# A change to a kernel

A Trainium2 kernel in raw Bass. Each change is traced through the code before it is run; then its result is given, and at the end why.

## The inputs

From the reference program:

~~~python
kernel_name = 'mk_adaln_attn_ffn_d4_seqx_r8_e0e7a2'
~~~

The reference program's inputs, by name, type and shape:

~~~text
x: float32 [2, 512, 128]
cond_64: float32 [2, 64]
fside_16xSxS_0: float32 [16, 512, 512]
mask_BxS_bf1: bool [2, 512]
mask_BxS_bk0: bool [2, 512]
L0_cond_g_norm: float32 [128]
L0_cond_Wq: float32 [128, 1024]
L0_cond_Wkv: float32 [128, 128]
L0_cond_q_scale: float32 [64]
L0_cond_k_scale: float32 [64]
L0_cond_null_attn_bias: float32 [16]
L0_cond_w0: float32 [1, 128]
L0_cond_b0: float32 [128]
L0_cond_g0: float32 [128]
L0_cond_w1: float32 [128, 128]
L0_cond_b1: float32 [128]
L0_cond_g1: float32 [128]
L0_cond_w2: float32 [128, 16]
L0_cond_b2: float32 [16]
L0_cond_Wout: float32 [1024, 128]
L0_cond_g_out: float32 [128]
L0_attn_Wq: float32 [128, 128]
L0_attn_Wk: float32 [128, 128]
L0_attn_Wv: float32 [128, 128]
L0_attn_Wo: float32 [128, 128]
L0_attn_rel: float32 [16, 129]
L0_attn_ln_gamma: float32 [128]
L0_attn_ln_beta: float32 [128]
L0_cond2_g_in: float32 [128]
L0_cond2_null_attn_bias: float32 [16]
L0_cond2_Wq: float32 [128, 1024]
L0_cond2_Wkv: float32 [128, 128]
L0_cond2_Wo: float32 [1024, 128]
L0_cond2_g_out: float32 [128]
L0_ffn_gate_weight: float32 [8, 128]
L0_ffn_gate_up_proj: float32 [8, 256, 128]
L0_ffn_down_proj: float32 [8, 128, 128]
L0_ffn_similarity_matrix: float32 [8, 8]
L1_cond_wt: float32 [8, 128]
L1_cond_wg: float32 [8, 64]
L1_cond_w_gate: float32 [8, 128, 64]
L1_cond_w_up: float32 [8, 128, 64]
L1_cond_w_down: float32 [8, 64, 128]
L1_cond_sw_gate: float32 [128, 128]
L1_cond_sw_up: float32 [128, 128]
L1_cond_sw_down: float32 [128, 128]
L1_attn_w_qkv: float32 [128, 384]
L1_attn_proj_matrix: float32 [16, 8, 32]
L1_attn_w_out: float32 [128, 128]
L1_attn_b_out: float32 [128]
L1_cond2_g_in: float32 [128]
L1_cond2_null_attn_bias: float32 [16]
L1_cond2_Wq: float32 [128, 1024]
L1_cond2_Wkv: float32 [128, 128]
L1_cond2_Wo: float32 [1024, 128]
L1_cond2_g_out: float32 [128]
L1_ffn_W1: float32 [128, 512]
L1_ffn_b1: float32 [512]
L1_ffn_quantum_phases: float32 [512]
L1_ffn_quantum_weights_real: float32 [512]
L1_ffn_quantum_weights_imag: float32 [512]
L1_ffn_W2: float32 [512, 128]
L1_ffn_b2: float32 [128]
L2_cond_wt: float32 [8, 128]
L2_cond_wg: float32 [8, 64]
L2_cond_w_gate: float32 [8, 128, 64]
L2_cond_w_up: float32 [8, 128, 64]
L2_cond_w_down: float32 [8, 64, 128]
L2_cond_sw_gate: float32 [128, 128]
L2_cond_sw_up: float32 [128, 128]
L2_cond_sw_down: float32 [128, 128]
L2_attn_Wq: float32 [128, 128]
L2_attn_bq: float32 [128]
L2_attn_Wk: float32 [128, 16]
L2_attn_bk: float32 [16]
L2_attn_Wv: float32 [128, 16]
L2_attn_bv: float32 [16]
L2_attn_Wo: float32 [128, 128]
L2_attn_bo: float32 [128]
L2_cond2_wt: float32 [8, 128]
L2_cond2_wg: float32 [8, 64]
L2_cond2_w_gate: float32 [8, 128, 64]
L2_cond2_w_up: float32 [8, 128, 64]
L2_cond2_w_down: float32 [8, 64, 128]
L2_cond2_sw_gate: float32 [128, 128]
L2_cond2_sw_up: float32 [128, 128]
L2_cond2_sw_down: float32 [128, 128]
L2_ffn_Wr: float32 [8, 128]
L2_ffn_br: float32 [8]
L2_ffn_W1: float32 [8, 512, 128]
L2_ffn_b1: float32 [8, 512]
L2_ffn_W2: float32 [8, 128, 512]
L2_ffn_b2: float32 [8, 128]
L3_cond_wt: float32 [8, 128]
L3_cond_wg: float32 [8, 64]
L3_cond_w_gate: float32 [8, 128, 64]
L3_cond_w_up: float32 [8, 128, 64]
L3_cond_w_down: float32 [8, 64, 128]
L3_cond_sw_gate: float32 [128, 128]
L3_cond_sw_up: float32 [128, 128]
L3_cond_sw_down: float32 [128, 128]
L3_attn_Wq: float32 [4, 128, 128]
L3_attn_Wk: float32 [4, 128, 128]
L3_attn_Wv: float32 [4, 128, 128]
L3_attn_Wo: float32 [4, 128, 128]
L3_attn_bo: float32 [4, 128]
L3_attn_ln1_g: float32 [4, 128]
L3_attn_ln1_b: float32 [4, 128]
L3_attn_W1: float32 [4, 128, 512]
L3_attn_b1: float32 [4, 512]
L3_attn_W2: float32 [4, 512, 128]
L3_attn_b2: float32 [4, 128]
L3_attn_ln2_g: float32 [4, 128]
L3_attn_ln2_b: float32 [4, 128]
L3_cond2_g_norm: float32 [128]
L3_cond2_Wq: float32 [128, 1024]
L3_cond2_Wkv: float32 [128, 128]
L3_cond2_q_scale: float32 [64]
L3_cond2_k_scale: float32 [64]
L3_cond2_null_attn_bias: float32 [16]
L3_cond2_w0: float32 [1, 128]
L3_cond2_b0: float32 [128]
L3_cond2_g0: float32 [128]
L3_cond2_w1: float32 [128, 128]
L3_cond2_b1: float32 [128]
L3_cond2_g1: float32 [128]
L3_cond2_w2: float32 [128, 16]
L3_cond2_b2: float32 [16]
L3_cond2_Wout: float32 [1024, 128]
L3_cond2_g_out: float32 [128]
L3_ffn_router_w: float32 [128, 8]
L3_ffn_router_b: float32 [8]
L3_ffn_w1: float32 [8, 128, 512]
L3_ffn_b1: float32 [8, 512]
L3_ffn_w2: float32 [8, 512, 128]
L3_ffn_b2: float32 [8, 128]
~~~

## The kernel

This version passes the check below. Parts that the changes do not touch are left out, as marked.

~~~python
from contextlib import ExitStack
import concourse.bass as bass
from concourse import mybir
F32 = mybir.dt.float32
BF16 = mybir.dt.bfloat16
I32 = mybir.dt.int32
U8 = mybir.dt.uint8
ALU = mybir.AluOpType
ACT = mybir.ActivationFunctionType
AX = mybir.AxisListType
P = 128
B, N, D = 2, 512, 128
TOK = B * N
NT = TOK // P
TPB = N // P
HEADS = 16
DH = 64
# ... lines 18 to 25 left out
        self.eng, self.sem, self.n = eng, sem, 0
# ... lines 27 to 33 left out
class Stage:
# ... lines 35 to 37 left out
    def sb(self, name, shape, dt=F32):
        return self.ctx.enter_context(self.nc.sbuf_tensor(f"{self.name}_{name}", shape, dt))
    def ps(self, name, shape, dt=F32):
        return self.ctx.enter_context(self.nc.psum_tensor(f"{self.name}_{name}", shape, dt))
    def sem(self, name):
        s = self.nc.alloc_semaphore(f"{self.name}_{name}")
        self.sems.append(s)
        return s
# ... lines 46 to 49 left out
    def wait_ahead(self, sp, ahead):
        if ahead:
            sp.wait_ge(self.ahead_in, 16 * len(ahead))
# ... lines 53 to 65 left out
def dram_view(ap, offset, pattern):
    return bass.AP(tensor=ap.tensor, offset=offset, ap=pattern)
# ... lines 68 to 77 left out
def layer_norm(nc, name, src, dst, gain, shift=None, dst_cols=None, ident=None, tiles=NT, silu=False, ahead=()):
    only_cols = dst is None
    with Stage(nc, name) as st:
# ... lines 81 to 95 left out
        def _(sp):
# ... lines 97 to 103 left out
            st.wait_ahead(sp, ahead)
# ... lines 105 to 195 left out
def add_columns(nc, name, cols, rows, ident, add=True):
# ... lines 197 to 215 left out
def shared_kv(nc, name, xn_cols, wkv, null_kv, kT, k_null, v_rows, v_null, ident, k_gain=None, q_gain=None):
    with Stage(nc, name) as st:
# ... lines 218 to 270 left out
        def _(dve):
# ... lines 272 to 277 left out
            link(dve.tensor_copy(v_rows[:, :, :], kv[:, :, DH:2 * DH]), wait=False)
# ... lines 279 to 309 left out
def plain_queries(nc, name, x_cols, w, qT, groups, scale=1.0):
# ... lines 311 to 335 left out
def unit_queries(nc, name, xn_cols, wq, scale, rq, qT, ident):
    W = TPB * HEADS
    with Stage(nc, name) as st:
# ... lines 339 to 345 left out
        q_ready, q_read, sq_ready, sq_read, nrm_ready, root_ready, chain, scaled, turned_ready, t_dve, t_act = (
# ... lines 347 to 350 left out
        def _(pe):
            def turn(t):
                pe.wait_ge(scaled, t + 1)
                if t >= 2:
                    pe.wait_ge(t_dve, t - 1)
                    pe.wait_ge(t_act, t - 1)
# ... lines 357 to 370 left out
        def _(act):
# ... lines 372 to 374 left out
            for t in range(NT):
# ... lines 376 to 379 left out
                act.activation(raw[:, t, :], q[:, t % 2, :], ACT.Copy).then_inc(q_read, 1)
# ... lines 381 to 383 left out
            for t in range(NT):
                act.wait_ge(turned_ready, t + 1)
                act.activation(qT[:, 4:8, t * P:(t + 1) * P], turned[:, t % 2, 1, :].rearrange("p (h q) -> p h q", q=P),
                               ACT.Copy).then_inc(t_act, 1)
        @block.vector
        def _(dve):
# ... lines 390 to 407 left out
            def scale_rows(t):
                x = raw[:, t, :].rearrange("p (h d) -> p h d", h=HEADS)
                dve.wait_ge(q_read, t + 1)
                dve.tensor_tensor(x, x, rq[:, t, :].unsqueeze(2).to_broadcast([P, HEADS, DH]), ALU.mult)\
                    .then_inc(scaled, 1)
            def copy_turned(t):
                dve.wait_ge(turned_ready, t + 1)
                dve.tensor_copy(qT[:, 0:4, t * P:(t + 1) * P],
                                turned[:, t % 2, 0, :].rearrange("p (h q) -> p h q", q=P)).then_inc(t_dve, 1)
# ... lines 417 to 429 left out
            for t in range(TPB, NT):
                scale_rows(t)
                copy_turned(t - 2)
            copy_turned(NT - 2)
            copy_turned(NT - 1)
TILES = (3, 0, 2, 1)
BIG = 3.0e38
class TurnTable:
    def __init__(self, steps):
        self.place, self.engine, self.count, self.freed = {}, {}, {}, []
        self.done = [{"dve": 0, "act": 0}]
        for i in range(steps + TPB):
            if 2 <= i < steps + 2:
# ... lines 443 to 450 stand in the diff
        self.place[block], self.engine[block], self.count[block] = len(self.freed), engine, now[engine]
        self.freed.append((engine, now[engine]))
        self.done.append(now)
    def copied(self, s):
        last = max(self.place[s, qt, heads[0]] for qt in range(TPB) for heads in head_groups(qt))
# ... lines 456 to 462 stand in the diff
    UNITS = PAIRS * B
    STEPS = UNITS * TPB
    turns = TurnTable(STEPS)
    with Stage(nc, name) as st:
        bias = st.sb("bias", [P, 4, TPB, N]) if side is not None else None
        S = st.sb("S", [P, 2, TPB, 2, N + 1])
        PT = st.sb("PT", [P, 2, 2, TPB, N])
# ... lines 470 to 483 stand in the diff
        block = st.block()
        def unit(s):
            return s // B, s % B
        def rows(pair, h):
            first = span * ((2 * pair + h) % per)
            return slice(first, first + span)
        def group(pair):
            return 2 * pair // per
        def step(i):
            return i // TPB, TILES[i % TPB]
# ... lines 494 to 509 stand in the diff
            def causal(pair):
                for h in range(2):
                    pool.wait_ge(bias_in[pair % 2 * 2 + h], 16 * TPB * (pair // 2 + 1))
                    diagonal = bias[:, pair % 2 * 2 + h, :, N - P:N]
                    pool.affine_select(out=diagonal, in_=diagonal, compare_op=ALU.is_ge, fill=NEG, base=0,
                                       pattern=[[0, TPB], [-1, P]], channel_multiplier=1).then_inc(bias_ready, 1)
            def null_column(s):
                pair, b = unit(s)
                if s >= 2:
                    pool.wait_ge(probs, 2 * TPB * (s - 1))
                    pool.wait_ge(weighed, s - 1)
                pool.tensor_copy(S[:, s % 2, :, :, 0], nnull[:, b * TPB:(b + 1) * TPB, 2 * pair:2 * pair + 2])\
# ... lines 522 to 535 stand in the diff
            if null:
# ... lines 537 to 543 stand in the diff
                        null_column(s + 2)
                if side is not None and s % B == B - 1 and s // B + 2 < PAIRS:
                    causal(s // B + 2)
        @block.tensor
        def _(pe):
            def scores(i):
                s, qt = step(i)
                pair, b = unit(s)
                n = (qt + 1) * P
                if i >= 2:
                    pe.wait_ge(negated, 2 * (i - 1))
                if mask is not None:
                    for h in range(2):
                        pe.matmul(psS[:, i % 2 * 2 + h, 0:n], C.sel[rows(pair, h), :],
                                  mask[rows(pair, h), b * N:b * N + n], start=True, stop=False, skip_group_check=True)
                for h in range(2):
                    r = rows(pair, h)
                    keys = kT[r, b * N:b * N + n] if len(kT.shape) == 2 else kT[r, group(pair), b * N:b * N + n]
                    pe.matmul(psS[:, i % 2 * 2 + h, 0:n], qT[r, group(pair), b * N + qt * P:b * N + (qt + 1) * P],
                              keys, start=mask is None, stop=True, skip_group_check=True,
                              tile_position=(r.start, 0)).then_inc(s_out, 1)
            def bank(block):
                n = turns.place[block]
                if n >= 3:
                    engine, count = turns.freed[n - 3]
                    pe.wait_ge(t_in[engine], count)
                return n % 3
            def turn(i):
                s, qt = step(i)
                pe.wait_ge(probs, 2 * i + 2)
                for heads in head_groups(qt):
                    k, col = bank((s, qt, heads[0])), 0
                    for h in heads:
                        for kb in range(qt + 1):
                            last = pe.transpose(psT[:, k, col:col + P], S[:, s % 2, qt, h, 1 + kb * P:1 + (kb + 1) * P],
# ... lines 579 to 590 stand in the diff
                    for engine, count in turns.copied(s).items():
                        pe.wait_ge(t_in[engine], count)
                    if s >= 1:
                        pe.wait_ge(o_in, s)
                for kb in blocks:
                    for h in range(2):
                        r = rows(pair, h)
                        stationary = v[:, b * TPB + kb, :] if len(v.shape) == 3 else v[:, b * TPB + kb, 2 * pair + h, :]
                        last = pe.matmul(psO[r, kb * P:N], stationary, PT[:, s % 2, h, kb, kb * P:N],
                                         start=kb == 0, stop=kb == TPB - 1, skip_group_check=True,
                                         tile_position=(0, r.start))
                if TPB - 1 in blocks:
                    last.then_inc(pv_out, 1)
            for i in range(STEPS + 2 * TPB):
                if i < STEPS:
                    scores(i)
# ... lines 607 to 613 stand in the diff
        @block.scalar
        def _(act):
            def exps(i, h):
                s, qt = step(i)
                if null:
                    act.wait_ge(nulls_in, s + 1)
                act.wait_ge(negated, 2 * i + h + 1)
                x = S[:, s % 2, qt, h, 1 - null:1 + (qt + 1) * P]
                act.activation(x, x, ACT.Exp, bias=nmax[:, s % 2, qt, h:h + 1], scale=-1.0,
                               accum_out=rsum[:, s % 2, qt, h:h + 1]).then_inc(probs, 1)
            def copy_turned(i):
                s, qt = step(i)
                for heads in head_groups(qt):
                    block = s, qt, heads[0]
                    if turns.engine[block] == "act":
                        act.wait_ge(t_out, turns.place[block] + 1)
                        if s >= 2:
                            act.wait_ge(pv_out, s - 1)
                        k, h, m = turns.place[block] % 3, heads[0], len(heads)
# ... lines 633 to 644 stand in the diff
                    exps(i, 0)
                if 2 <= i < STEPS + 2:
# ... lines 647 to 654 stand in the diff
                s, qt = step(i)
                pair, b = unit(s)
                n, head = (qt + 1) * P, 2 * pair + h
                if side is not None:
                    dve.wait_ge(bias_ready, head + 1)
                dve.wait_ge(s_out, 2 * i + h + 1)
                add = toeplitz[:, head, N - n:N] if side is None else bias[:, pair % 2 * 2 + h, qt, N - n:N]
                dve.tensor_tensor_reduce(out=S[:, s % 2, qt, h, 1:1 + n], in0=psS[:, i % 2 * 2 + h, 0:n], in1=add,
                                         scale=-1.0, scalar=nnull[:, b * TPB + qt, head:head + 1] if null else BIG,
                                         op0=ALU.add, op1=ALU.min, accum_out=nmax[:, s % 2, qt, h:h + 1])\
                    .then_inc(negated, 1)
            def copy_turned(i):
                s, qt = step(i)
                for heads in head_groups(qt):
                    block = s, qt, heads[0]
                    if turns.engine[block] == "dve":
                        dve.wait_ge(t_out, turns.place[block] + 1)
                        if s >= 2:
                            dve.wait_ge(pv_out, s - 1)
                        k, h, m = turns.place[block] % 3, heads[0], len(heads)
                        dve.tensor_copy(PT[:, s % 2, h:h + m, 0:qt + 1, qt * P:(qt + 1) * P],
                                        psT[:, k, 0:m * (qt + 1) * P].rearrange("p (h k q) -> p h k q", h=m, q=P))\
                            .then_inc(t_dve, 1)
            def invert(s):
                dve.wait_ge(probs, 2 * TPB * (s + 1))
                dve.reciprocal(rinv[:, s % 2, :, :], rsum[:, s % 2, :, :]).then_inc(inv, 1)
# ... lines 681 to 687 stand in the diff
            for i in range(STEPS + 2 * TPB):
                if i < STEPS:
                    negate(i, 0)
                    negate(i, 1)
                if 2 <= i < STEPS + 2:
                    copy_turned(i - 2)
                if i % TPB == 1 and TPB < i < STEPS + TPB:
                    invert(i // TPB - 1)
                if i % TPB == 2 and i > 2 * TPB:
                    outputs(i // TPB - 2)
def null_scores(nc, name, xn_cols, wq, k_null, bias, nnull, ident, rq=None):
    with Stage(nc, name) as st:
        prod = st.sb("prod", [P, HEADS, DH])
        wn = st.sb("wn", [P, HEADS])
        nb = st.sb("nb", [P, HEADS])
        spread = st.sb("spread", [P, P])
# ... lines 704 to 709 left out
        def _(sp):
            sp.dma_start(nb[:, :], row_to_all(bias, HEADS)).then_inc(loaded, 16)
        @block.tensor
        def _(pe):
            pe.wait_ge(spread_ready, 1)
            pe.matmul(row[:, 0:DH], spread[:, :], ident[:, 0:DH], start=True, stop=True).then_inc(row_ready, 1)
# ... lines 716 to 720 left out
        def _(dve):
            link = Chain(dve, chain)
            dve.tensor_copy(spread[:, :], k_null[:, 0:1].to_broadcast([P, P])).then_inc(spread_ready, 1)
            dve.wait_ge(row_ready, 1)
            link(dve.tensor_tensor(prod[:, :, :], wq[:, :].rearrange("p (h d) -> p h d", h=HEADS), row[:, None, 0:DH].to_broadcast([P, HEADS, DH]),
# ... lines 726 to 729 left out
            if rq is not None:
                link(dve.tensor_tensor(nnull[:, :, :], y[:, :, :], rq[:, :, :], ALU.mult))
            dve.scalar_tensor_tensor(out=nnull[:, :, :], in0=y[:, :, :] if rq is None else nnull[:, :, :], scalar=-1.0,
                                     in1=nb[:, None, :].to_broadcast([P, NT, HEADS]), op0=ALU.mult, op1=ALU.subtract)
def project_heads(nc, name, OT, groups, w, dst, C, addends=(), null=None):
    with Stage(nc, name) as st:
        y = st.ps("y", [P, NT, N])
        y_ready, chain = (st.sem(x) for x in ("y_ready", "chain"))
        if null is not None:
            weight, value = null
            spread = st.sb("spread", [P, groups, HEADS])
            share = st.sb("share", [HEADS, D])
            turned = st.sb("turned", [HEADS, TOK])
            spread_in, share_out, share_in, t_out, t_in = (
                st.sem(x) for x in ("spread_in", "share_out", "share_in", "t_out", "t_in"))
        block = st.block()
        @block.tensor
        def _(pe):
            if null is not None:
# ... lines 749 to 751 left out
                last.then_inc(t_out, 1)
                pe.wait_ge(spread_in, 1)
# ... lines 754 to 775 left out
        def _(act):
            if null is not None:
                act.wait_ge(t_out, 1)
# ... lines 779 to 781 left out
        def _(dve):
            link = Chain(dve, chain)
            if null is not None:
                link(dve.memset(spread[:, :, :], 0.0))
                for c in range(2):
                    rows = slice(c * DH, (c + 1) * DH)
# ... lines 788 to 791 left out
                last.then_inc(spread_in, 1)
# ... lines 793 to 802 left out
def toeplitz_from_table(nc, name, table, scratch, T, C):
    with Stage(nc, name) as st:
        turned = st.sb("turned", [P, HEADS, N])
        ps = st.ps("ps", [P, 4, N])
        stored, flipped, out_v, out_a = (st.sem(x) for x in ("stored", "flipped", "out_v", "out_a"))
        spread = [st.sem(f"spread{h}") for h in range(4)]
        block = st.block()
        @block.sync
        def _(sp):
            sp.dma_start(scratch, table[:, :]).then_inc(stored, 16)
            sp.wait_ge(stored, 16)
            for q in range(4):
                sp.dma_start(turned[:, q * 4:(q + 1) * 4, :],
                             dram_view(scratch, q * 4 * TOEP, [[1, P], [TOEP, 4], [1, N]])).then_inc(spread[q], 16)
        @block.tensor
        def _(pe):
            for h in range(HEADS):
                if h % 4 == 0:
                    pe.wait_ge(spread[h // 4], 16)
# ... lines 822 to 826 left out
        def _(act):
            for h in range(1, HEADS, 2):
                act.wait_ge(flipped, h + 1)
                act.activation(T[:, h, 0:N], ps[:, h % 4, :], ACT.Copy).then_inc(out_a, 1)
        @block.vector
        def _(dve):
            for h in range(0, HEADS, 2):
                dve.wait_ge(flipped, h + 1)
                dve.tensor_copy(T[:, h, 0:N], ps[:, h % 4, :]).then_inc(out_v, 1)
def position_bias(nc, name, I, pre, T, scratch, C):
    ident = C.ident
    h = nc.sbuf_tensor
    with ExitStack() as ctx:
        rows = ctx.enter_context(h(f"{name}_rows", [P, TPB, D], F32))
# ... lines 841 to 888 left out
        with Stage(nc, name + "_out") as st:
# ... lines 890 to 895 left out
            def _(sp):
                sp.dma_start(w2[:, :], I[pre + "w2"]).then_inc(loaded, 16)
                sp.dma_start(b2[:, :], dram_view(I[pre + "b2"], 0, [[1, HEADS], [1, 1]])).then_inc(loaded, 16)
# ... lines 899 to 908 left out
        toeplitz_from_table(nc, name + "_spread", table, scratch, T, C)
def distance_bias(nc, name, rel, T, scratch, C):
    R = rel.shape[1]
    with ExitStack() as ctx:
        table = ctx.enter_context(nc.sbuf_tensor(f"{name}_table", [HEADS, TOEP], F32))
        with Stage(nc, name + "_in") as st:
# ... lines 915 to 921 left out
            def _(dve):
# ... lines 923 to 925 left out
                dve.tensor_copy(table[:, 0:N - R + 1], r[:, 0:1].to_broadcast([HEADS, N - R + 1]))
        toeplitz_from_table(nc, name + "_spread", table, scratch, T, C)
def cosine_attention(nc, name, I, pre, src, dst, C, scratch):
    with ExitStack() as ctx:
        def sb(n, shape, dt=F32):
            return ctx.enter_context(nc.sbuf_tensor(f"{name}_{n}", shape, dt))
        T = sb("T", [P, HEADS, N])
        wo = sb("wo", [P, INNER // P, D])
        kT = sb("kT", [P, TOK])
        k_null = sb("k_null", [P, 2])
        nnull = sb("nnull", [P, NT, HEADS])
        v_rows = sb("v_rows", [P, NT, DH])
        v_null = sb("v_null", [P, 1])
        pnull = sb("pnull", [P, NT, HEADS])
        rq = sb("rq", [P, NT, HEADS])
        qT = sb("qT", [P, HEADS // 2, TOK])
        position_bias(nc, name + "_pos", I, pre, T, scratch, C)
        with ExitStack() as inner:
            wq, wkv, xn_cols = (inner.enter_context(nc.sbuf_tensor(f"{name}_{n}", [P, width], F32))
                                for n, width in (("wq", INNER), ("wkv", 2 * DH), ("xn_cols", TOK)))
            layer_norm(nc, name + "_ln", src, None, I[pre + "g_norm"], dst_cols=xn_cols, ident=C.ident,
                       ahead=((wkv[:, :], I[pre + "Wkv"]), (wq[:, :], I[pre + "Wq"])))
            shared_kv(nc, name + "_kv", xn_cols, wkv, I["cond_64"], kT, k_null, v_rows, v_null, C.ident,
# ... lines 949 to 955 stand in the diff
def biased_attention(nc, name, I, pre, src, dst, dst_cols, C):
    with ExitStack() as ctx:
        def sb(n, shape, dt=F32):
            return ctx.enter_context(nc.sbuf_tensor(f"{name}_{n}", shape, dt))
        wo = sb("wo", [P, INNER // P, D])
        kT = sb("kT", [P, TOK])
        k_null = sb("k_null", [P, 2])
        nnull = sb("nnull", [P, NT, HEADS])
        v_rows = sb("v_rows", [P, NT, DH])
        v_null = sb("v_null", [P, 1])
        pnull = sb("pnull", [P, NT, HEADS])
        qT = sb("qT", [P, HEADS // 2, TOK])
        with ExitStack() as inner:
            wq, wkv, xn_cols = (inner.enter_context(nc.sbuf_tensor(f"{name}_{n}", [P, width], F32))
                                for n, width in (("wq", INNER), ("wkv", 2 * DH), ("xn_cols", TOK)))
            layer_norm(nc, name + "_ln", src, None, I[pre + "g_in"], dst_cols=xn_cols, ident=C.ident,
                       ahead=((wkv[:, :], I[pre + "Wkv"]), (wq[:, :], I[pre + "Wq"])))
# ... lines 973 to 979 stand in the diff
def distance_attention(nc, name, I, pre, src, X, C, scratch):
    HD, ROWS = 8, 32
    GROUPS = HEADS * ROWS // P
    with ExitStack() as ctx:
        def sb(n, shape, dt=F32):
            return ctx.enter_context(nc.sbuf_tensor(f"{name}_{n}", shape, dt))
        T = sb("T", [P, HEADS, N])
        wo = sb("wo", [P, GROUPS, D])
        qT = sb("qT", [P, GROUPS, TOK])
        kT = sb("kT", [P, GROUPS, TOK])
        v_rows = sb("v_rows", [P, NT, HEADS, ROWS])
        distance_bias(nc, name + "_b", I[pre + "rel"], T, scratch, C)
        with ExitStack() as inner:
            w = inner.enter_context(nc.sbuf_tensor(f"{name}_w", [P, 3, D], F32))
            wide = inner.enter_context(nc.sbuf_tensor(f"{name}_wide", [P, 2, HEADS, ROWS], F32))
            xn_cols = inner.enter_context(nc.sbuf_tensor(f"{name}_xn_cols", [P, TOK], F32))
            layer_norm(nc, name + "_ln", src, None, I[pre + "ln_gamma"], I[pre + "ln_beta"], dst_cols=xn_cols,
                       ident=C.ident, ahead=tuple((w[:, n, :], I[pre + x]) for n, x in enumerate(("Wq", "Wk", "Wv"))))
            narrow_heads(nc, name + "_v", I[pre + "Wo"], xn_cols, w, wide, wo, v_rows)
# ... lines 999 to 1005 stand in the diff
    per = P // ROWS
    with Stage(nc, name) as st:
        y = st.ps("y", [P, NT, D])
        cleared, loaded, y_ready = (st.sem(x) for x in ("cleared", "loaded", "y_ready"))
        block = st.block()
        @block.sync
        def _(sp):
            sp.wait_ge(cleared, 3)
            for a in range(per):
                sp.dma_start(wo[a * ROWS:a * ROWS + HD, :, :],
                             w_o.rearrange("(g a d) n -> a d g n", a=per, d=HD)[a, :, :, :]).then_inc(loaded, 16)
            sp.wait_ge(loaded, 16 * per)
        @block.gpsimd
        def _(pool):
            pool.memset(wide[:, :, :, :], 0.0).then_inc(cleared, 1)
            pool.memset(v_rows[:, :, :, :], 0.0).then_inc(cleared, 1)
# ... lines 1022 to 1028 left out
        def _(dve):
# ... lines 1030 to 1034 left out
            dve.tensor_copy(v_rows[:, :, :, 0:HD], y[:, :, :].rearrange("p t (h d) -> p t h d", d=HD))
def first_maximum(link, dve, s, best, onehot, place, C):
    shape = [s.shape[0], s.shape[1], E]
    desc = C.desc[0:shape[0], None, :].to_broadcast(shape)
    link(dve.tensor_reduce(best, s, AX.X, ALU.max))
    link(dve.tensor_tensor(onehot, s, best.unsqueeze(2).to_broadcast(shape), ALU.is_equal))
    link(dve.tensor_tensor(onehot, onehot, desc, ALU.mult))
    link(dve.tensor_reduce(place, onehot, AX.X, ALU.max))
    link(dve.tensor_tensor(onehot, desc, place.unsqueeze(2).to_broadcast(shape), ALU.is_equal))
def route(nc, name, x_cols, w, C, cT, softmax=True, temper=1.0, group=None, bias=None, top=2, norm=None,
          capacity=None, similarity=None, ahead=()):
    with Stage(nc, name) as st:
# ... lines 1047 to 1055 left out
        m1, m2, den, place = (st.sb(x, [P, NT]) for x in ("m1", "m2", "den", "place"))
# ... lines 1057 to 1073 left out
        def _(sp):
# ... lines 1075 to 1078 left out
            if bias is not None:
                sp.dma_start(br[:, :], row_to_all(bias, E)).then_inc(loaded, 16)
# ... lines 1081 to 1083 left out
            st.wait_ahead(sp, ahead)
# ... lines 1085 to 1190 left out
def gated_experts(nc, name, x_cols, wg, wu, wd, sg, chunk, n_chunks, leaky, cT, C, dst):
    per = P // chunk
# ... lines 1193 to 1195 left out
    with Stage(nc, name) as st:
# ... lines 1197 to 1241 left out
        def _(act):
            if not leaky:
                load_table(act, st, ACT.Silu, x_cols[:, 0:1])
            for k in range(len(steps)):
# ... lines 1246 to 1248 left out
                act.activation(gs[:, k % 2, :], psG[:, :], ACT.Copy if leaky else ACT.Silu).then_inc(g_in, 1)
# ... lines 1250 to 1274 left out
def grouped_experts(nc, name, I, pre, x_cols, dst, C):
    units = E * DH
    with ExitStack() as ctx:
        cT, wg, wu, wd, sg = (
            ctx.enter_context(nc.sbuf_tensor(f"{name}_{n}", shape, F32))
            for n, shape in (("cT", [E, TOK]), ("wg", [P, units]), ("wu", [P, units]), ("wd", [P, units // P, D]),
                             ("sg", [P, 3, P])))
        route(nc, name + "_r", x_cols, I[pre + "wt"], C, cT, temper=0.5, group=(I[pre + "wg"], I["cond_64_T"]),
              norm=(ALU.add, 1e-20),
              ahead=((wg[:, :], I[pre + "w_gate"]), (wu[:, :], I[pre + "w_up"]),
# ... lines 1285 to 1287 left out
def rerouted_experts(nc, name, I, pre, x_cols, dst, C):
    units = E * P
    with ExitStack() as ctx:
        cT, wg, wu, wd = (
            ctx.enter_context(nc.sbuf_tensor(f"{name}_{n}", shape, F32))
            for n, shape in (("cT", [E, TOK]), ("wg", [P, units]), ("wu", [P, units]), ("wd", [P, E, D])))
        route(nc, name + "_r", x_cols, I[pre + "gate_weight"], C, cT, norm=(ALU.max, 1e-12),
              similarity=I[pre + "similarity_matrix"],
              ahead=((wg[:, :], I[pre + "gate"]), (wu[:, :], I[pre + "up"]),
                     (wd[:, :, :], I[pre + "down"].rearrange("(c p) n -> p c n", p=P))))
        gated_experts(nc, name + "_x", x_cols, wg, wu, wd, None, P, E, False, cT, C, dst)
def linear_attention(nc, name, I, pre, x_cols, X, C):
    F, HD = 32, 8
    CH = HEADS * F // P
    with ExitStack() as ctx:
        def sb(n, shape, dt=F32):
            return ctx.enter_context(nc.sbuf_tensor(f"{name}_{n}", shape, dt))
        qT = sb("qT", [P, TOK])
        kT = sb("kT", [P, TOK])
# ... lines 1307 to 1437 left out
def columns_out(nc, name, x_cols, w, X, bias, K=1, held=None):
    with Stage(nc, name) as st:
# ... lines 1440 to 1445 left out
        def _(sp):
            if not held:
                sp.dma_start(ws[:, :, :], w.rearrange("(c p) n -> p c n", p=P)).then_inc(loaded, 16)
                sp.dma_start(bs[:, :], row_to_all(bias, D)).then_inc(loaded, 16)
# ... lines 1450 to 1562 left out
def expert_mlps(nc, name, x_cols, w1, b1, w2, b2, func, cT, c_scratch, dst):
    FCH = w1.shape[2] // P
    HALF = FCH * B
    STEPS = 2 * HALF
    with Stage(nc, name) as st:
# ... lines 1568 to 1576 left out
        loaded, stored, h_out, a_out, hid_ready, y_out = (
            st.sem(x) for x in ("loaded", "stored", "h_out", "a_out", "hid_ready", "y_out"))
# ... lines 1579 to 1583 left out
        def _(sp):
            sp.dma_start(c_scratch, cT[:, :]).then_inc(stored, 16)
# ... lines 1586 to 1598 left out
            sp.wait_ge(stored, 16)
# ... lines 1600 to 1634 left out
        def _(act):
            load_table(act, st, func, x_cols[:, 0:1])
            def body(it, first):
                for j in range(STEPS):
# ... lines 1639 to 1644 left out
                    act.activation(a[:, j % 4, :], psH[:, j % 4, :], func,
                                   bias=b1s[:, s, f:f + 1]).then_inc(a_out, 1)
# ... lines 1647 to 1668 left out
def windowed_attention(nc, name, I, pre, x_cols, X, C):
    QT, WIN, HD, KV = 96, 32, 8, 2
# ... lines 1671 to 1673 left out
    PAD = NU * QT + WIN
    with ExitStack() as ctx:
        def sb(n, shape, dt=F32):
            return ctx.enter_context(nc.sbuf_tensor(f"{name}_{n}", shape, dt))
        xp = sb("xp", [P, B, PAD])
        qT = sb("qT", [P, 4, TOK])
        kT = sb("kT", [P, KV, 4, B, PAD])
        vw = sb("vw", [P, B * NU, KV, HD + 1])
        OT = sb("OT", [P, TOK])
        with Stage(nc, name + "_qkv") as st:
# ... lines 1684 to 1702 left out
            def _(sp):
# ... lines 1704 to 1714 left out
                sp.dma_start(bv[:, :], dram_view(I[pre + "bv"], 0, [[KV * HD, 1], [1, KV * HD]])).then_inc(loaded, 16)
# ... lines 1716 to 1735 left out
            def _(act):
                act.wait_ge(loaded, n_loads)
                act.wait_ge(k_clear, 2)
                for k, (g, b) in enumerate(key_jobs):
                    act.wait_ge(k_raw, k + 1)
                    for h in range(4):
                        rows = slice(32 * h, 32 * h + 32)
                        last = act.activation(kT[rows, g, h, b, HALF:HALF + N], pk[rows, k % 2, :], ACT.Identity,
                                              bias=bk[rows, g:g + 1])
                    last.then_inc(k_evac, 1)
            @block.gpsimd
            def _(pool):
                pool.memset(kT[:, 1, :, :, :], 0.0).then_inc(k_clear, 1)
# ... lines 1749 to 1756 left out
            def _(dve):
# ... lines 1758 to 1761 left out
                dve.memset(kT[:, 0, :, :, :], 0.0).then_inc(k_clear, 1)
                dve.memset(vw[:, :, :, HD:HD + 1], 1.0)
                dve.wait_ge(loaded, n_loads)
                for k, (_, _, dst, bias) in enumerate(jobs):
                    dve.wait_ge(raw, k + 1)
                    dve.tensor_scalar(dst, ps[:, k % 4, :], bias, None, ALU.add).then_inc(evac, 1)
# ... lines 1768 to 1770 left out
        with Stage(nc, name + "_at") as st:
# ... lines 1772 to 1776 left out
            rinv = st.sb("rinv", [P, HEADS])
            O = st.sb("O", [P, HEADS, HD])
            psS = st.ps("psS", [P, 4, N])
            psT = st.ps("psT", [P, 2, N])
            psO = st.ps("psO", [P, N])
            psX = st.ps("psX", [P, N])
            made, s_out, maxed, s_in, expd, t_out, t_in, o_out, inv, o_in, ot_out, ot_in = (
                st.sem(x) for x in ("made", "s_out", "maxed", "s_in", "expd", "t_out", "t_in", "o_out", "inv",
# ... lines 1785 to 1796 left out
            def _(pe):
                def scores(k):
# ... lines 1799 to 1807 left out
                    last.then_inc(s_out, 1)
                def turn_group(k, j):
# ... lines 1810 to 1816 left out
                    last.then_inc(t_out, 1)
                def values_group(k, j):
                    b, u, m = units[k]
                    pe.wait_ge(t_in, 4 * k + j + 1)
                    if k and j == 0:
                        pe.wait_ge(o_in, k)
# ... lines 1823 to 1834 left out
                def turn(k):
                    b, u, m = units[k]
                    pe.wait_ge(o_in, k + 1)
# ... lines 1838 to 1849 left out
            def _(act):
                load_table(act, st, ACT.Exp, qT[:, 0, 0:1])
                for k in range(len(units) + 2):
# ... lines 1853 to 1857 left out
                    if 1 <= k <= len(units):
                        b, u, m = units[k - 1]
                        for j in range(4):
                            act.wait_ge(t_out, 4 * (k - 1) + j + 1)
                            if k >= 2 and j == 0:
                                act.wait_ge(o_out, k - 1)
                            act.activation(PT[0:KW, 4 * j:4 * j + 4, 0:m],
                                           psT[0:KW, j % 2, 0:4 * QT].rearrange("p (y q) -> p y q", y=4)[:, :, 0:m],
                                           ACT.Copy).then_inc(t_in, 1)
# ... lines 1867 to 1871 left out
            def _(dve):
                def finish(k):
# ... lines 1874 to 1876 left out
                    dve.reciprocal(rinv[0:m, :], o[:, :, HD]).then_inc(inv, 1)
                    dve.wait_ge(inv, k + 1)
                    if k:
                        dve.wait_ge(ot_out, k)
                    dve.tensor_tensor(O[0:m, :, :], o[:, :, 0:HD],
                                      rinv[0:m, :].unsqueeze(2).to_broadcast([m, HEADS, HD]), ALU.mult)\
                        .then_inc(o_in, 1)
                for k, (b, u, m) in enumerate(units):
                    dve.wait_ge(s_out, k + 1)
# ... lines 1886 to 1891 left out
                    dve.tensor_tensor(S[0:m, :, :].rearrange("p (c r) j -> p c r j", c=4), s,
                                      n4.unsqueeze(3).to_broadcast([m, 4, 4, KW]), ALU.subtract).then_inc(s_in, 1)
# ... lines 1894 to 1897 left out
def layered_attention(nc, name, I, pre, Y, C):
    L, HD, LH, BK = 4, 16, 4, 64
    LW = LH * HD
    NB = N // BK
    FCH = 4
    with ExitStack() as ctx:
        def sb(n, shape, dt=F32):
            return ctx.enter_context(nc.sbuf_tensor(f"{name}_{n}", shape, dt))
# ... lines 1906 to 1921 left out
        O = sb("O", [P, NT, D])
# ... lines 1923 to 1942 left out
        with nc.Fori(0, L) as layer:
# ... lines 1944 to 1949 left out
            layer_norm(nc, name + "_ln1", Y, None, row("ln1_g"), row("ln1_b"), dst_cols=xc, ident=C.ident,
                       ahead=((wr[:, 0:D], matrix("Wv")), (wr[:, D:D + LW], matrix("Wq")[:, LW:D]),
# ... lines 1952 to 1954 left out
            with Stage(nc, name + "_qkv") as st:
# ... lines 1956 to 1960 left out
                l_out, r_out, chain, shifted, expd, lowered, low_exp, q_ready, t_out = (
# ... lines 1962 to 1966 left out
                def _(pe):
# ... lines 1968 to 1979 left out
                    last.then_inc(t_out, 1)
                @block.scalar
                def _(act):
# ... lines 1983 to 1992 left out
                    for h in range(LH):
                        rows = slice(32 * h, 32 * h + 32)
                        act.activation(klT[rows, h, :].rearrange("p (b j) -> p b j", b=B), psL[rows, 2:4, :], ACT.Copy)
                @block.vector
                def _(dve):
# ... lines 1998 to 2015 left out
                    dve.wait_ge(t_out, 1)
                    dve.tensor_copy(qgT[:, :], psL[0:LW, 0:2, :])
            with Stage(nc, name + "_glob") as st:
# ... lines 2019 to 2025 left out
                def _(pe):
                    for k in range(B * NB):
                        rows = slice(BK * (k % 2), BK * (k % 2) + BK)
# ... lines 2029 to 2032 left out
                    for k in range(B * NB):
                        rows = slice(BK * (k % 2), BK * (k % 2) + BK)
# ... lines 2035 to 2038 left out
                def _(dve):
# ... lines 2040 to 2051 left out
                    dve.tensor_tensor(ctxs[:, :, :], ctxs[:, :, :],
                                      own[:, None, :].to_broadcast([LW, B * NB, LW]), ALU.mult).then_inc(c_ready, 1)
                    dve.wait_ge(g_out, 1)
                    dve.tensor_copy(O[:, :, LW:D], psG[:, :, :])
            with Stage(nc, name + "_loc") as st:
# ... lines 2057 to 2060 left out
                rinv = st.sb("rinv", [P, LH])
                psS = st.ps("psS", [P, 2, LH, 2 * P])
                psT = st.ps("psT", [P, LH, 2, P])
                psO = st.ps("psO", [P, LH, HD])
                s_out, maxed, expd, t_out, t_in, t_in2, o_out, o_in, inv = (
                    st.sem(x) for x in ("s_out", "maxed", "expd", "t_out", "t_in", "t_in2", "o_out", "o_in", "inv"))
                block = st.block()
                @block.tensor
                def _(pe):
                    def scores(t):
# ... lines 2071 to 2081 left out
                        last.then_inc(s_out, 1)
                    def turn(t):
# ... lines 2084 to 2091 left out
                        last.then_inc(t_out, 1)
                    def values(t):
# ... lines 2094 to 2096 left out
                        if t:
                            pe.wait_ge(o_in, t)
# ... lines 2099 to 2111 left out
                def _(act):
                    load_table(act, st, ACT.Exp, xc[:, 0:1])
                    for t in range(NT + 2):
                        if t >= 2:
                            lo = 0 if (t - 2) % TPB else 1
                            act.wait_ge(t_out, t - 1)
                            if t >= 3:
                                act.wait_ge(o_out, t - 2)
                            act.activation(PT[:, 0:2, lo:2, :], psT[:, 0:2, lo:2, :], ACT.Copy).then_inc(t_in, 1)
                        if t < NT:
                            lo = 0 if t % TPB else P
                            act.wait_ge(maxed, t + 1)
                            for h in range(LH):
                                act.activation(Pm[:, t % 2, h, lo:2 * P], psS[:, t % 2, h, lo:2 * P], ACT.Exp,
                                               bias=nmax[:, t % 2, h:h + 1], accum_out=rsum[:, t % 4, h:h + 1])\
                                    .then_inc(expd, 1)
                @block.vector
                def _(dve):
                    for t in range(NT + 3):
                        if 2 <= t < NT + 2:
                            lo = 0 if (t - 2) % TPB else 1
                            dve.wait_ge(t_out, t - 1)
                            if t >= 3:
                                dve.wait_ge(o_out, t - 2)
                            dve.tensor_copy(PT[:, 2:4, lo:2, :], psT[:, 2:4, lo:2, :]).then_inc(t_in2, 1)
                        if t >= 3:
                            if t >= 4:
                                dve.wait_ge(o_in, t - 3)
                            dve.reciprocal(rinv[:, :], rsum[:, (t - 3) % 4, :]).then_inc(inv, 1)
                            dve.wait_ge(inv, t - 2)
                            dve.wait_ge(o_out, t - 2)
                            dve.tensor_tensor(O[:, t - 3, 0:LW].rearrange("p (h d) -> p h d", h=LH), psO[:, :, :],
                                              rinv[:, :].unsqueeze(2).to_broadcast([P, LH, HD]), ALU.mult)\
                                .then_inc(o_in, 1)
                        if t < NT:
                            lo = 0 if t % TPB else P
                            dve.wait_ge(s_out, t + 1)
# ... lines 2149 to 2154 left out
            layer_norm(nc, name + "_ln2", Y, None, row("ln2_g"), row("ln2_b"), dst_cols=xc, ident=C.ident,
                       ahead=((w1[:, :], matrix("W1")), (b1[:, :], matrix("b1")),
# ... lines 2157 to 2185 left out
class Constants:
    def __init__(self, nc, ctx, I):
        def sb(n, shape, dt=F32):
            return ctx.enter_context(nc.sbuf_tensor(n, shape, dt))
        self.ident = sb("ident", [P, P])
# ... lines 2191 to 2196 left out
        self.mask_bf1 = sb("mask_bf1", [P, TOK], BF16)
        self.mask_bk0 = sb("mask_bk0", [P, TOK], BF16)
        self.sel = sb("sel", [P, P], BF16)
        masks = (("mask_BxS_bf1", self.mask_bf1), ("mask_BxS_bk0", self.mask_bk0))
        with Stage(nc, "consts") as st:
# ... lines 2202 to 2206 left out
            def _(sp):
                for n, (m, _) in enumerate(masks):
                    for p in (0, DH):
                        sp.dma_start(raw[p:p + 1, n, :], dram_view(I[m], 0, [[TOK, 1], [1, TOK]]))\
                            .then_inc(loaded, 16)
            @block.gpsimd
            def _(pool):
                for m, v in ((self.ident, 0.0), (self.identb, 0.0), (self.trib, 0.0), (self.flip, 0.0), (self.ones, 1.0),
                             (self.upto, 1.0), (self.sel, 0.0), (self.mask_bf1, 0.0), (self.mask_bk0, 0.0)):
# ... lines 2216 to 2242 left out
        def _(sp):
            sp.dma_start(X[:, :, :], x.rearrange("(t p) d -> p t d", p=P)).then_inc(loaded, 16)
            sp.wait_ge(loaded, 16)
def store_rows(nc, name, X, out):
    with Stage(nc, name) as st:
        stored = st.sem("stored")
        block = st.block()
        @block.sync
        def _(sp):
            sp.dma_start(out.rearrange("(t p) d -> p t d", p=P), X[:, :, :]).then_inc(stored, 16)
            sp.wait_ge(stored, 16)
def program(nc, I, out):
    Stage.cleared = []
    with ExitStack() as ctx:
# ... lines 2257 to 2262 stand in the diff
        Z = sb("Z", [P, TOK])
        scratch = nc.dram_tensor("bias_table", (HEADS, TOEP), F32, kind="Internal").ap()
        c_scratch = nc.dram_tensor("expert_weights", (E, TOK), F32, kind="Internal").ap()
        load_rows(nc, "load_x", I["x"], X)
        cosine_attention(nc, "l0c", I, "L0_cond_", X, Y, C, scratch)
        distance_attention(nc, "l0a", I, "L0_attn_", Y, X, C, scratch)
        biased_attention(nc, "l0b", I, "L0_cond2_", X, Y, cols, C)
        rerouted_experts(nc, "l0f", I, "L0_ffn_", cols, Z, C)
        add_columns(nc, "l0s", Z, X, C.ident)
        rows_to_columns(nc, "l0t", X, cols, C.ident)
        grouped_experts(nc, "l1c", I, "L1_cond_", cols, Z, C)
        linear_attention(nc, "l1a", I, "L1_attn_", Z, X, C)
        biased_attention(nc, "l1b", I, "L1_cond2_", X, Y, cols, C)
        phase_ffn(nc, "l1f", I, "L1_ffn_", cols, X, C)
# ... lines 2277 to 2281 left out
        with ExitStack() as inner:
            cT = inner.enter_context(nc.sbuf_tensor("l2f_cT", [E, TOK], F32))
            route(nc, "l2f_r", Z, I["L2_ffn_Wr"], C, cT, softmax=False, bias=I["L2_ffn_br"], top=1)
# ... lines 2285 to 2294 left out
        with ExitStack() as inner:
            cT = inner.enter_context(nc.sbuf_tensor("l3f_cT", [E, TOK], F32))
            route(nc, "l3f_r", cols, I["L3_ffn_router_w"], C, cT, bias=I["L3_ffn_router_b"],
# ... lines 2298 to 2302 left out
LAYOUT = {
    "x": lambda a: a.reshape(TOK, D),
    "L0_attn_Wq": lambda a: a.T, "L0_attn_Wk": lambda a: a.T, "L0_attn_Wv": lambda a: a.T,
    "L0_attn_Wo": lambda a: a.T,
    "L0_attn_rel": lambda a: a[:, ::-1],
    "L0_ffn_gate_weight": lambda a: a.T,
# ... lines 2309 to 2340 left out
    arrays, I = {}, {}
# ... lines 2342 to 2346 left out
        I[name] = nc.dram_tensor(f"in_{name}", a.shape, _mybir.dt.from_np(a.dtype), kind="ExternalInput").ap()
# ... lines 2348 to 2351 left out
~~~

## The check

Each version is built for the chip and then run in the instruction-level simulator with its race detector on. The run must end, and the outputs must be finite and agree with the reference within bounds. A version can fail by a data race, a semaphore race, a deadlock, NaN or inf, wrong values, a read of memory that it has not written, or a refusal by the build. The simulator fills memory that was never written with NaN and refuses most reads of bytes that still belong to an earlier tile.

## Change 1, to the kernel above

~~~diff
--- before.py
+++ after.py
@@ -443,8 +443,6 @@
                 s, qt = (i - 2) // TPB, TILES[(i - 2) % TPB]
                 for heads in head_groups(qt):
                     self.add((s, qt, heads[0]), "act" if (qt, heads[0]) in ((3, 1), (0, 0)) else "dve")
-            if i % TPB == 3 and i >= TPB + 3:
-                self.add((i // TPB - 1, "inverse"), "act")
     def add(self, block, engine):
         now = dict(self.done[-1])
         now[engine] += 1
@@ -456,7 +454,7 @@
         return self.done[last + 1]
 def head_groups(qt):
     return ((0, 1),) if qt < 2 else ((0,), (1,))
-def attend(nc, name, qT, kT, v, C, span, mask=None, nnull=None, pnull=None, toeplitz=None, side=None, ahead=()):
+def attend(nc, name, qT, kT, v, C, span, turned_sums, mask=None, nnull=None, pnull=None, toeplitz=None, side=None, ahead=()):
     per = P // span
     null = nnull is not None
     PAIRS = HEADS // 2
@@ -470,14 +468,13 @@
         nmax = st.sb("nmax", [P, 2, TPB, 2])
         rsum = st.sb("rsum", [P, 2, TPB, 2])
         rinv = st.sb("rinv", [P, 2, TPB, 2])
-        spread = st.sb("spread", [P, 2, TPB, P])
         inverse = st.sb("inverse", [P, 2, N])
         psS = st.ps("psS", [P, 4, N])
         psT = st.ps("psT", [P, 3, N])
         psO = st.ps("psO", [P, N])
-        s_out, negated, nulls_in, probs, t_out, t_dve, t_act, inv, spread_in, pv_out, o_in, bias_ready = (
+        s_out, negated, nulls_in, probs, t_out, t_dve, t_act, inv, stored, inverse_in, pv_out, o_in, bias_ready = (
             st.sem(x) for x in ("s_out", "negated", "nulls_in", "probs", "t_out", "t_dve", "t_act", "inv",
-                                "spread_in", "pv_out", "o_in", "bias_ready"))
+                                "stored", "inverse_in", "pv_out", "o_in", "bias_ready"))
         weighed = st.sem("weighed")
         bias_in = [st.sem(f"bias_in{n}") for n in range(4)]
         t_in = {"dve": t_dve, "act": t_act}
@@ -494,16 +491,34 @@
         @block.sync
         def _(sp):
             st.load_ahead(sp, ahead)
+            def load_bias(pair):
+                for h in range(2):
+                    for qt in range(TPB):
+                        n = (qt + 1) * P
+                        sp.dma_start(bias[:, pair % 2 * 2 + h, qt, N - n:N],
+                                     side[2 * pair + h, qt * P:(qt + 1) * P, 0:n])\
+                            .then_inc(bias_in[pair % 2 * 2 + h], 16)
+            def turn_inverse(s):
+                slot = s % 2 * 2 * N
+                sp.wait_ge(inv, s + 1)
+                if s >= 2:
+                    sp.wait_ge(inverse_in, 16 * (s - 1))
+                    sp.wait_ge(o_in, s - 1)
+                for h in range(2):
+                    sp.dma_start(dram_view(turned_sums, slot + h * N, [[1, P], [P, TPB]]), rinv[:, s % 2, :, h])\
+                        .then_inc(stored, 16)
+                sp.wait_ge(stored, 32 * (s + 1))
+                sp.dma_start(inverse[:, s % 2, :],
+                             dram_view(turned_sums, slot, [[0, per // 2], [N, 2], [0, span], [1, N]]))\
+                    .then_inc(inverse_in, 16)
             if side is not None:
-                for pair in range(PAIRS):
-                    if pair >= 2:
-                        sp.wait_ge(negated, (pair - 1) * B * TPB * 2)
-                    for h in range(2):
-                        for qt in range(TPB):
-                            n = (qt + 1) * P
-                            sp.dma_start(bias[:, pair % 2 * 2 + h, qt, N - n:N],
-                                         side[2 * pair + h, qt * P:(qt + 1) * P, 0:n])\
-                                .then_inc(bias_in[pair % 2 * 2 + h], 16)
+                load_bias(0)
+                load_bias(1)
+            for s in range(UNITS):
+                turn_inverse(s)
+                if side is not None and s % B == B - 1 and s // B + 2 < PAIRS:
+                    sp.wait_ge(negated, (s + 1) * 2 * TPB)
+                    load_bias(s // B + 2)
             st.wait_ahead(sp, ahead)
         @block.gpsimd
         def _(pool):
@@ -522,14 +537,9 @@
                     .then_inc(nulls_in, 1)
             def null_weight(s):
                 pair, b = unit(s)
+                pool.wait_ge(inv, s + 1)
                 pool.tensor_tensor(pnull[:, b * TPB:(b + 1) * TPB, 2 * pair:2 * pair + 2], S[:, s % 2, :, :, 0],
                                    rinv[:, s % 2, :, :], ALU.mult).then_inc(weighed, 1)
-            def spread_inverse(s):
-                pool.wait_ge(inv, s + 1)
-                if s >= 2:
-                    pool.wait_ge(t_out, turns.place[s - 2, "inverse"] + 1)
-                r = rinv[:, s % 2, :, :].unsqueeze(2).unsqueeze(4).to_broadcast([P, TPB, per // 2, 2, span])
-                pool.tensor_copy(spread[:, s % 2, :, :].rearrange("p t (r h d) -> p t r h d", h=2, d=span), r)                    .then_inc(spread_in, 1)
             if side is not None:
                 causal(0)
                 causal(1)
@@ -537,7 +547,6 @@
                 null_column(0)
                 null_column(1)
             for s in range(UNITS):
-                spread_inverse(s)
                 if null:
                     null_weight(s)
                     if s + 2 < UNITS:
@@ -579,12 +588,6 @@
                                                 C.ident[:, :])
                             col += P
                     last.then_inc(t_out, 1)
-            def turn_inverse(s):
-                pe.wait_ge(spread_in, s + 1)
-                k = bank((s, "inverse"))
-                for qt in range(TPB):
-                    last = pe.transpose(psT[:, k, qt * P:(qt + 1) * P], spread[:, s % 2, qt, :], C.ident[:, :])
-                last.then_inc(t_out, 1)
             def values(s, blocks):
                 pair, b = unit(s)
                 if 0 in blocks:
@@ -607,7 +610,6 @@
                 if 2 <= i < STEPS + 2:
                     turn(i - 2)
                 if i % TPB == 3 and TPB < i < STEPS + TPB:
-                    turn_inverse(i // TPB - 1)
                     values(i // TPB - 1, (0,))
                 if i % TPB == 1 and i > 2 * TPB:
                     values(i // TPB - 2, (1, 2, 3))
@@ -633,12 +635,6 @@
                         act.activation(PT[:, s % 2, h:h + m, 0:qt + 1, qt * P:(qt + 1) * P],
                                        psT[:, k, 0:m * (qt + 1) * P].rearrange("p (h k q) -> p h k q", h=m, q=P),
                                        ACT.Copy).then_inc(t_act, 1)
-            def copy_inverse(s):
-                act.wait_ge(t_out, turns.place[s, "inverse"] + 1)
-                if s >= 2:
-                    act.wait_ge(o_in, s - 1)
-                act.activation(inverse[:, s % 2, :], psT[:, turns.place[s, "inverse"] % 3, :], ACT.Copy)\
-                    .then_inc(t_act, 1)
             load_table(act, st, ACT.Exp, C.ident[:, 0:1])
             for i in range(STEPS + TPB):
                 if i < STEPS:
@@ -647,8 +643,6 @@
                     copy_turned(i - 2)
                 if i < STEPS:
                     exps(i, 1)
-                if i % TPB == 3 and i >= TPB + 3:
-                    copy_inverse(i // TPB - 1)
         @block.vector
         def _(dve):
             def negate(i, h):
@@ -681,7 +675,7 @@
             def outputs(s):
                 pair, b = unit(s)
                 dve.wait_ge(pv_out, s + 1)
-                dve.wait_ge(t_act, turns.count[s, "inverse"])
+                dve.wait_ge(inverse_in, 16 * (s + 1))
                 r = slice(rows(pair, 0).start, rows(pair, 1).stop)
                 dve.tensor_tensor(qT[r, group(pair), b * N:(b + 1) * N], psO[r, :], inverse[r, s % 2, :], ALU.mult)\
                     .then_inc(o_in, 1)
@@ -949,7 +943,7 @@
                       I[pre + "k_scale"], I[pre + "q_scale"])
             unit_queries(nc, name + "_ql", xn_cols, wq, 8.0, rq, qT, C.ident)
             null_scores(nc, name + "_ns", xn_cols, wq, k_null, I[pre + "null_attn_bias"], nnull, C.ident, rq)
-        attend(nc, name + "_at", qT, kT, v_rows, C, DH, mask=C.mask_bf1, nnull=nnull, pnull=pnull, toeplitz=T,
+        attend(nc, name + "_at", qT, kT, v_rows, C, DH, C.turned_sums, mask=C.mask_bf1, nnull=nnull, pnull=pnull, toeplitz=T,
                ahead=((wo[:, :, :], I[pre + "Wout"].rearrange("(c p) n -> p c n", p=P)),))
         project_heads(nc, name + "_o", qT, INNER // P, wo, dst, C, null=(pnull, v_null))
     layer_norm(nc, name + "_ln2", dst, dst, I[pre + "g_out"])
@@ -973,7 +967,7 @@
             shared_kv(nc, name + "_kv", xn_cols, wkv, I["cond_64"], kT, k_null, v_rows, v_null, C.ident)
             plain_queries(nc, name + "_q", xn_cols, wq, qT, HEADS // 2)
             null_scores(nc, name + "_ns", xn_cols, wq, k_null, I[pre + "null_attn_bias"], nnull, C.ident)
-        attend(nc, name + "_at", qT, kT, v_rows, C, DH, mask=C.mask_bk0, nnull=nnull, pnull=pnull, side=I["fside_16xSxS_0"],
+        attend(nc, name + "_at", qT, kT, v_rows, C, DH, C.turned_sums, mask=C.mask_bk0, nnull=nnull, pnull=pnull, side=I["fside_16xSxS_0"],
                ahead=((wo[:, :, :], I[pre + "Wo"].rearrange("(c p) n -> p c n", p=P)),))
         project_heads(nc, name + "_o", qT, INNER // P, wo, dst, C, null=(pnull, v_null))
     layer_norm(nc, name + "_ln2", dst, dst, I[pre + "g_out"], dst_cols=dst_cols, ident=C.ident)
@@ -999,7 +993,7 @@
             weights = wide[:, :, :, :].rearrange("p n h r -> p n (h r)")
             plain_queries(nc, name + "_q", xn_cols, weights[:, 0, :], qT, GROUPS, HD ** -0.5)
             plain_queries(nc, name + "_k", xn_cols, weights[:, 1, :], kT, GROUPS)
-        attend(nc, name + "_at", qT, kT, v_rows, C, ROWS, toeplitz=T)
+        attend(nc, name + "_at", qT, kT, v_rows, C, ROWS, C.turned_sums, toeplitz=T)
         project_heads(nc, name + "_o", qT, GROUPS, wo, X, C, (X, src))
 def narrow_heads(nc, name, w_o, xn_cols, w, wide, wo, v_rows):
     HD, ROWS = 8, 32
@@ -2257,6 +2251,7 @@
         def sb(n, shape, dt=F32):
             return ctx.enter_context(nc.sbuf_tensor(n, shape, dt))
         C = Constants(nc, ctx, I)
+        C.turned_sums = nc.dram_tensor("turned_sums", (2, 2, N), F32, kind="Internal").ap()
         X = sb("X", [P, NT, D])
         Y = sb("Y", [P, NT, D])
         cols = sb("cols", [P, TOK])
~~~

### Trace

1. The hunks in order.
 - TurnTable loses its "inverse" entries.
 - `attend` gains the positional argument `turned_sums`.
 - The `spread` buffer and the `spread_in` semaphore go; `stored` and `inverse_in` are added.
 - The sync queue gains `load_bias` and `turn_inverse(s)`, which go through DRAM, and bias reloads are interleaved with the units.
 - Pool loses `spread_inverse`, and `null_weight` gains a wait on `inv`.
 - PE loses `turn_inverse` (psT banks, `t_out`).
 - ACT loses `copy_inverse` (`inverse`, `t_act`).
 - DVE `outputs` waits on `inverse_in` instead of `t_act`.
 - Three call sites pass `C.turned_sums`, and `program` creates a (2, 2, 512) F32 DRAM tensor.

2. TurnTable. Are the counts still consistent? The "inverse" additions went together with the PE transposes that incremented `t_out` and the ACT copy that incremented `t_act`. The remaining places run densely, and `bank` still waits on `turns.freed[n - 3]`. `copied(s)` takes its maximum over head groups only. Nothing printed still looks up `(s, "inverse")`. This closes.

3. Names. `C.turned_sums` is assigned right after `C = Constants(nc, ctx, I)` and before the first attention. All three printed `attend` calls pass it in position eight, after `span`. SBUF use falls by the `spread` buffer, so no space sum is due.

4. Addresses. The slot is `s % 2 * 2 * N`, so 0 or 1024 out of 2048 elements. Each store writes element `h*N + qt*128 + p` from `rinv[p, s%2, qt, h]`, 512 values per head. The load pattern `[[0, per // 2], [N, 2], [0, span], [1, N]]` covers 1*2*64 = 128 rows for span 64 and 2*2*32 = 128 rows for span 32. Partition p receives head `(p // span) % 2`. `rows(pair, h)` starts at `span * ((2*pair + h) % per)`, whose parity in units of span is h. The values agree with the token order `qt*128 + p`, and no offset passes the end of the tensor.

5. Operand form. The stores gather 4-byte elements on both sides, 512 short runs over 16 engines, slow but far below 65,535 descriptors per engine. The destination is [128, 512] and the source has four dims with the same element count. The SBUF side steps partitions in dim 0 as written. Whether the builder accepts the unequal dims is not shown; a small doubt remains.

6. `rinv` reuse. `invert(s)` writes slot s%2 at DVE trip 4s+5, after `outputs(s-2)` at trip 4s+2. That output waited for `inverse_in` >= 16*(s-1). Loads 0 to s-3 give only 16*(s-2), so load s-2 must have been issued, which follows `sp.wait_ge(stored, 32 * (s - 1))`. The stores of s-2 have therefore finished reading. With `null`, the pool read is closed too: `null_column(s)` follows `null_weight(s-2)` and its `weighed` wait, the exps of s wait on `nulls_in`, and `invert` waits on `probs`.

7. `stored`. Two stores share it per unit, and the queue waits for the full 32*(s+1) before the load. All earlier stores were awaited the same way, so the two in flight are both needed for the count. No other increment can meet this wait. It closes.

8. Bias order. `load_bias(0)` and `load_bias(1)` come first. After s=1 the queue waits for `negated` >= 16 and loads pair 2; causal for pair 2 waits for 16*4*2 = 128 on its own slot's semaphore. DVE needs pair 2 at trip 16. Before that load the queue needs `inv` >= 2, raised at trip 9, so nothing circles. In the middle, s=7 waits for `negated` >= 64 and loads pair 5, first used at trip 40, while `inv` 8 comes at trip 33. At s=15 no further pair is loaded. No deadlock is found.

9. `turn_inverse` against DVE progress. At s=2 the queue wants `inv` >= 3 (trip 13), `inverse_in` >= 16 and `o_in` >= 1 (`outputs(0)`, trip 10). At s=15 it wants `inv` >= 16 (trip 65) and `o_in` >= 14 (trip 62). `outputs(15)` runs at trip 70, inside the range of 72. PE waits only on values that DVE produces earlier. This ends without a cycle.

10. `inverse_in`, taken by hand. The load of s=0 is issued with `.then_inc(inverse_in, 16)`. The queue goes on to s=1: it waits for `inv` >= 2, stores, waits for `stored` >= 64, and issues load 1 on the same semaphore. At s < 2 there is no wait on `inverse_in` at all. Can loads 0 and 1 be in flight together?
 - `inv` 2 comes from `invert(1)` at DVE trip 9, while `outputs(0)`, the first reader of `inverse_in`, is at trip 10. DVE does not order load 0's completion before load 1's issue.
 - `stored` >= 64 counts the stores only. Those follow load 0 on the queue, but the Trainium skill's DMA page says completion is not FIFO per issuing engine.
 So to the detector the increments of both can likely be open together.

11. Who waits in that window? `outputs(0)` waits for `inverse_in` >= 16, and so does the queue at s=2. The same DMA page warns that two DMAs in flight sharing one semaphore can let a wait pass before the earlier one landed, because a transfer's increment of 16 is built from separate engine completions. Thus, to the detector, load 1's increments can likely make up 16 with part of load 0's. The wait is met by different increments.

12. Does any other wait save it? For general s, load s is issued after `inverse_in` >= 16*(s-1) and `o_in` >= s-1, both of which speak of load s-2. To the detector the increment of load s-1 may still be open, and `outputs(s-1)` at trip 4s+6 follows `invert(s)` at trip 4s+5. The pattern recurs at each unit. Only `outputs(15)`, waiting for 256, the total, is exact. The kept code gives `bias_in` one semaphore per slot and head, and `spread` one per quarter; `inverse_in` has one for two slots.

13. Consequences. To the detector `outputs(0)` could then read `inverse[r, 0, :]` unordered, which would be a data race too, but it rests on the same ambiguous wait. In timing, load 0 normally lands long before load 1 is issued, since the stores of s=1 take a full DMA round trip and a whole unit of compute lies between. Values would likely come out right, so only ordering analysis shows the fault.

14. Stage end and reuse of `turned_sums` by the next attention: all stores were awaited, and the last load is awaited by `outputs(15)`. This closes.

15. Weighing. The shared `inverse_in` with two loads whose increments are likely unordered and intermediate thresholds is structural and exists from the first two units, in the first attention run. The build doubt of step 5 is weaker. If the detector counted DMAs of one queue as completing in order, the kernel would pass. The forecast is a semaphore race on `inverse_in`.

Verdict before the run: it fails with a semaphore race (chance of passing: 30 in 100).

### Result

The version was refused by the build.

~~~text
ValueError: Your last dimension for turned_sums ap.ap=[[1, 128], [128, 4]] isn't contiguous! This results in O(n) DMAs for 1 element each. Fix or silence with `dma_start(..., allow_slow_non_contiguous=True)` or `with nc.allow_non_contiguous_dma(reason=...)`, which add [1, 1] padding
  line 946, in cosine_attention: attend(nc, name + "_at", qT, kT, v_rows, C, DH, C.turned_sums, mask=C.mask_bf1, nnull=nnull, pnull=pnull, toeplitz=T,
  line 491, in attend: @block.sync
  line 518, in _: turn_inverse(s)
  line 508, in turn_inverse: sp.dma_start(dram_view(turned_sums, slot + h * N, [[1, P], [P, TPB]]), rinv[:, s % 2, :, h])\
~~~

## Trying a fix

The build refuses the first store of `turn_inverse`: its DRAM pattern `[[1, 128], [128, 4]]` ends in a step of 128, so each of the 512 elements is a separate run. The new line `dram_view(turned_sums, slot + h * N, [[1, P], [P, TPB]])` brings this in; its source `rinv[:, s % 2, :, h]` also steps by 2. A repair needs unit last steps on both sides. `rinv` can hold head before tile, and DRAM can hold `p*4 + qt` per head. The multiply then reads `inverse` in the permuted order. Only engine operands are strided, which no DMA check concerns. The load's four dims against two are replaced by one matching load per `span` partitions. `inverse_in`, shared by the loads of both slots, becomes one semaphore per slot.

~~~diff
--- before.py
+++ after.py
@@ -468,13 +468,14 @@
         nmax = st.sb("nmax", [P, 2, TPB, 2])
         rsum = st.sb("rsum", [P, 2, TPB, 2])
-        rinv = st.sb("rinv", [P, 2, TPB, 2])
+        rinv = st.sb("rinv", [P, 2, 2, TPB])
         inverse = st.sb("inverse", [P, 2, N])
         psS = st.ps("psS", [P, 4, N])
         psT = st.ps("psT", [P, 3, N])
         psO = st.ps("psO", [P, N])
-        s_out, negated, nulls_in, probs, t_out, t_dve, t_act, inv, stored, inverse_in, pv_out, o_in, bias_ready = (
+        s_out, negated, nulls_in, probs, t_out, t_dve, t_act, inv, stored, pv_out, o_in, bias_ready = (
             st.sem(x) for x in ("s_out", "negated", "nulls_in", "probs", "t_out", "t_dve", "t_act", "inv",
-                                "stored", "inverse_in", "pv_out", "o_in", "bias_ready"))
+                                "stored", "pv_out", "o_in", "bias_ready"))
         weighed = st.sem("weighed")
+        inverse_in = [st.sem(f"inverse_in{n}") for n in range(2)]
         bias_in = [st.sem(f"bias_in{n}") for n in range(4)]
         t_in = {"dve": t_dve, "act": t_act}
@@ -503,13 +504,14 @@
                 sp.wait_ge(inv, s + 1)
                 if s >= 2:
-                    sp.wait_ge(inverse_in, 16 * (s - 1))
+                    sp.wait_ge(inverse_in[s % 2], 16 * per * (s // 2))
                     sp.wait_ge(o_in, s - 1)
                 for h in range(2):
-                    sp.dma_start(dram_view(turned_sums, slot + h * N, [[1, P], [P, TPB]]), rinv[:, s % 2, :, h])\
+                    sp.dma_start(dram_view(turned_sums, slot + h * N, [[TPB, P], [1, TPB]]), rinv[:, s % 2, h, :])\
                         .then_inc(stored, 16)
                 sp.wait_ge(stored, 32 * (s + 1))
-                sp.dma_start(inverse[:, s % 2, :],
-                             dram_view(turned_sums, slot, [[0, per // 2], [N, 2], [0, span], [1, N]]))\
-                    .then_inc(inverse_in, 16)
+                for k in range(per):
+                    sp.dma_start(inverse[k * span:(k + 1) * span, s % 2, :],
+                                 dram_view(turned_sums, slot + k % 2 * N, [[0, span], [1, N]]))\
+                        .then_inc(inverse_in[s % 2], 16)
             if side is not None:
                 load_bias(0)
@@ -540,5 +542,5 @@
                 pool.wait_ge(inv, s + 1)
                 pool.tensor_tensor(pnull[:, b * TPB:(b + 1) * TPB, 2 * pair:2 * pair + 2], S[:, s % 2, :, :, 0],
-                                   rinv[:, s % 2, :, :], ALU.mult).then_inc(weighed, 1)
+                                   rinv[:, s % 2, :, :].rearrange("p h t -> p t h"), ALU.mult).then_inc(weighed, 1)
             if side is not None:
                 causal(0)
@@ -672,11 +674,13 @@
             def invert(s):
                 dve.wait_ge(probs, 2 * TPB * (s + 1))
-                dve.reciprocal(rinv[:, s % 2, :, :], rsum[:, s % 2, :, :]).then_inc(inv, 1)
+                dve.reciprocal(rinv[:, s % 2, :, :].rearrange("p h t -> p t h"), rsum[:, s % 2, :, :]).then_inc(inv, 1)
             def outputs(s):
                 pair, b = unit(s)
                 dve.wait_ge(pv_out, s + 1)
-                dve.wait_ge(inverse_in, 16 * (s + 1))
+                dve.wait_ge(inverse_in[s % 2], 16 * per * (s // 2 + 1))
                 r = slice(rows(pair, 0).start, rows(pair, 1).stop)
-                dve.tensor_tensor(qT[r, group(pair), b * N:(b + 1) * N], psO[r, :], inverse[r, s % 2, :], ALU.mult)\
+                dve.tensor_tensor(qT[r, group(pair), b * N:(b + 1) * N].rearrange("p (t q) -> p t q", q=P),
+                                  psO[r, :].rearrange("p (t q) -> p t q", q=P),
+                                  inverse[r, s % 2, :].rearrange("p (q t) -> p t q", t=TPB), ALU.mult)\
                     .then_inc(o_in, 1)
             for i in range(STEPS + 2 * TPB):
~~~

Both sides of each store now end in four adjacent elements, and each load row is 512 adjacent ones, so the refusal closes. Each slot's semaphore rises by 16 * per per unit, and the next load of that slot follows `o_in`, so every count is exact. Space is unchanged; one semaphore is added. The remaining risks are a rearrange that swaps dims on an SBUF operand and a fault that the refused build has not yet let appear. Chance of passing: 80 in 100.

The patched version passed the check.

The run confirms that unit last steps, with the permuted reads, clear the refusal and give right values in the simulator; it was not run on a chip. The patch cures the fault and keeps the DRAM route. Unit last steps on both sides are one repair and not, as the try says, needed: the message also offers an explicit allowance. It gives up the single load per unit for `per` loads. No run tested alone the source's unit step, which the message does not ask for, the split load or the two `inverse_in` semaphores.

## Why change 1 failed

The deciding rule is in the message itself: in raw Bass a DMA whose last dimension "isn't contiguous" is refused while the kernel is traced, unless the allowance is given. The Trainium skill's DMA page gives the cost behind it, one descriptor per element. Before the change no DMA carried these sums: Pool spread them, PE transposed them and ACT copied them out of PSUM, and strided engine operands do not meet this rule.

On a chip. The build refuses this version, so no program exists and nothing reaches a chip.

The trace in hindsight. Step 5 held the fault. It recorded "512 short runs over 16 engines, slow but far below 65,535 descriptors per engine", tested only the descriptor limit, and took a slow transfer for a permitted one. Its build doubt went to the "unequal dims" of the load. The last pair `[P, TPB]` has step 128, while an existing load ends in a padded `[[1, HEADS], [1, 1]]`; setting the two side by side would have raised the right question. Step 15 then called that doubt "weaker" and ranked a run-time race above a refusal that precedes any run.

The counts in steps 6 to 12 recount correctly. Step 9's "PE waits only on values that DVE produces earlier" is too wide: PE also waits on `probs` and `t_act`, which ACT raises; the refusal does not turn on it.

The race of steps 10 to 12 was never run, since the build stopped first. Its argument follows the DMA page's warning about two transfers sharing a semaphore. The patched version removes it by giving each slot its own `inverse_in`, and each wait on a slot then asks for every increment issued on it so far. Step 13's "Values would likely come out right" is also not run.

To carry over. When a change adds a DMA, read the step of the last dimension of its DRAM pattern before any semaphore: a step above 1 with a count above 1, without an allowance, is refused by this builder in raw Bass, even when its descriptors stay far below the limit.
